# A change to a kernel

A Trainium2 kernel in Tile for eight cores. Each change is traced through the code before it is run; then its result is given, and at the end why.

## The inputs

From the reference program:

~~~python
kernel_name = 'mk_adaln_ffn_d1_seqx_r2_286705'
~~~

The reference program's inputs, by name, type and shape, before any split over the cores:

~~~text
x: bfloat16 [2, 2048, 512]
cond_1024: bfloat16 [2, 512]
L0_cond_Wx: bfloat16 [512, 512]
L0_cond_Wh: bfloat16 [512, 512]
L0_cond_b: bfloat16 [512]
L0_ffn_w1: bfloat16 [2048, 512]
L0_ffn_b1: bfloat16 [2048]
L0_ffn_w2: bfloat16 [512, 2048]
L0_ffn_b2: bfloat16 [512]
~~~

## The kernel

This version passes the check below. Lines that stand in the diff are not repeated here, as marked.

~~~python
# ... lines 1 to 3 stand in the diff
import concourse.tile as tile
from concourse import libnrt, mybir
from concourse.replica_groups import get_dma_mask_from_physical
F32 = mybir.dt.float32
F16 = mybir.dt.float16
BF16 = mybir.dt.bfloat16
# ... lines 10 to 31 stand in the diff
            pa = libnrt.PhysicalAddress.from_phys(first, node_id=arm.node_id_4)
            masks = [get_dma_mask_from_physical(phys(arm.logical - rank + r), first) for r in range(8)]
            cc.remote_dma(dst[:, rank, :], src, remote_sem=cc.sems[0], pid=pa.pnc, routing_id=pa.rid,
                          dma_engine_mask=masks[rank])
            if rank == 0:
                cc.wait_inc(cc.sems[0], sum(bin(m).count("1") for m in masks), acquire=[dst])
def kernel(tc, ins, outs):
    nc = tc.nc
    x, cond = ins["x"], ins["cond_1024"]
    Wx, Wh, rb = ins["L0_cond_Wx"], ins["L0_cond_Wh"], ins["L0_cond_b"]
    w1, b1, w2, b2 = ins["L0_ffn_w1"], ins["L0_ffn_b1"], ins["L0_ffn_w2"], ins["L0_ffn_b2"]
    out = outs[0]
# ... lines 44 to 313 stand in the diff
~~~

## The check

Each version is built for the chip and then run in the instruction-level simulator with its race detector on. The run must end, and the outputs must be finite and agree with the reference within bounds. A version can fail by a data race, a semaphore race, a deadlock, NaN or inf, wrong values, a read of memory that it has not written, or a refusal by the build. The simulator fills memory that was never written with NaN and refuses most reads of bytes that still belong to an earlier tile. Tile gives a tile its slot at its first write; tiles of one tag take their slots in the order in which the code first writes them, while other ready work may be reordered; a deadlock over slots is found when the kernel is built.

## Change 1, to the kernel above

~~~diff
--- before.py
+++ after.py
@@ -1,3 +1,4 @@
+import ml_dtypes
 import numpy as np
 from contextlib import ExitStack
 import concourse.bass as bass
@@ -10,22 +11,39 @@
 ALU = mybir.AluOpType
 ACTF = mybir.ActivationFunctionType
 AX = mybir.AxisListType
-PSUM = bass.MemoryType.PSUM
+ENG = mybir.EngineType
 W = 18
-L = 4
+L = 8
 S = W + L
 TOWN = 256
 C = TOWN // L
 CC = C + 1
 HC = -(-S // L)
-PITCH = CC + (CC % 2)
+NT = C + HC
+NR = 2 * NT
+PITCH = CC + 1
 GROUP = [list(range(8))]
+MAGIC = 12582912.0
 def input_shard_spec():
     cores = ("core_a", "core_b", "hbm")
     return {"L0_ffn_w1": (cores, None), "L0_ffn_w2": (cores, None)}
+def rank_tables():
+    t = np.zeros((8, NR, 2 * NR + 24), np.float32)
+    for r in range(8):
+        halo = float(r > 0)
+        for b in range(2):
+            for c in range(C):
+                t[r, b * C + c, b * NT + HC + c] = 1.0
+            for c in range(HC):
+                t[r, 2 * C + b * HC + c, b * NT + c] = halo
+            t[r, 0, NR + b * NT:NR + b * NT + HC] = halo
+            t[r, 0, NR + b * NT + HC:NR + (b + 1) * NT] = 1.0
+        for i in range(24):
+            t[r, i, 2 * NR + i] = 1.0 if i >= 8 else float(r == 0)
+    return t.astype(ml_dtypes.bfloat16)
 def send_to_first(tc, dst, src, stream):
     with tc.collective(replica_groups=GROUP, shared_outs=[dst], sems=1, stream=stream) as cc:
-        for arm in tc.SwitchCoreId([mybir.EngineType.Pool], n=512):
+        for arm in tc.SwitchCoreId([ENG.Pool], n=512):
             rank = arm.logical % 8
             phys = lambda n: libnrt.logical_to_physical_core_id(n, arm.node_id_4)
             first = phys(arm.logical - rank)
@@ -44,270 +62,364 @@
     es = ExitStack()
     with es:
         P = es.enter_context(tc.sbuf_pool(name="main", bufs=1))
-        hp = es.enter_context(tc.sbuf_pool(name="hist", bufs=3))
-        wp = es.enter_context(tc.sbuf_pool(name="work", bufs=2))
-        flags_np = np.zeros((8, 2), np.float32)
-        flags_np[1:, 0] = 1.0
-        flags_np[0, 1] = 1.0
-        flags_d = nc.inline_tensor(flags_np, name="rank_flags")
+        rn = ExitStack()
+        R = rn.enter_context(tc.sbuf_pool(name="rnn", bufs=1, reuse_waits="tile"))
+        hp = rn.enter_context(tc.sbuf_pool(name="hist", bufs=3, reuse_waits="tile"))
+        pp = rn.enter_context(tc.psum_pool(name="ring", bufs=1))
+        ring = [[pp.tile([128, 512], F32, name=f"ps{b}{i}") for i in range(3)] for b in range(2)]
+        tpp = pp.tile([128, 512], F32, name="tpp")
+        pop = pp.tile([128, 512], F32, name="pop")
+        es.enter_context(tc.manual_schedule())
+        tab_d = nc.inline_tensor(rank_tables(), name="rank_tables")
         eye_d = nc.inline_tensor(np.eye(128, dtype=np.float32), name="eye_f32")
-        pid = nc.sync.partition_id()
-        xv = x[:, :, :].rearrange("b (c j) d -> b c (j d)", j=L)
-        xo = P.tile([128, L, 512], BF16, name="xo")
-        halo = P.tile([2 * HC, L, 512], BF16, name="halo")
-        for b in range(2):
-            nc.sync.dma_start(
-                out=xo[b * C:(b + 1) * C, :, :].rearrange("p j d -> p (j d)"),
-                in_=xv[b, bass.ds(pid * C, C), :])
-        hoff = nc.s_assert_within(pid * C - HC * (pid > 0), 0, 7 * C)
-        for b in range(2):
-            nc.sync.dma_start(
-                out=halo[b * HC:(b + 1) * HC, :, :].rearrange("p j d -> p (j d)"),
-                in_=xv[b, bass.ds(hoff, HC), :])
-        flags = P.tile([128, 2], F32, name="flags")
-        nc.sync.dma_start(out=flags[:], in_=flags_d[bass.ds(pid, 1), :].broadcast_to([128, 2]))
-        wxs = P.tile([128, 4, 512], BF16, name="wxs")
-        whs = P.tile([128, 4, 512], BF16, name="whs")
-        nc.scalar.dma_start(out=wxs[:], in_=Wx[:, :].rearrange("(k p) h -> p k h", p=128))
-        nc.gpsimd.dma_start(out=whs[:], in_=Wh[:, :].rearrange("(k p) h -> p k h", p=128))
-        small = P.tile([28, 128], BF16, name="small")
-        nc.scalar.dma_start(out=small[0:4, :], in_=rb[:].rearrange("(m p) -> m p", p=128))
-        nc.scalar.dma_start(out=small[4:12, :], in_=cond[:, :].rearrange("b (k p) -> (b k) p", p=128))
-        nc.scalar.dma_start(out=small[12:28, :], in_=b1[:].rearrange("(m p) -> m p", p=128))
-        eye = P.tile([128, 128], F32, name="eye")
-        nc.scalar.dma_start(out=eye[:], in_=eye_d[:, :])
-        eyeb = P.tile([128, 128], BF16, name="eyeb")
-        nc.vector.tensor_copy(eyeb[:], eye[:])
-        eyeh = P.tile([128, 128], F16, name="eyeh")
-        nc.vector.tensor_copy(eyeh[:], eye[:])
-        w1s = P.tile([128, 2, 512], BF16, name="w1s")
-        nc.gpsimd.dma_start(out=w1s[:], in_=w1[:, :].rearrange("(h p) d -> p h d", p=128))
-        w2s = P.tile([64, 2048], BF16, name="w2s")
-        nc.gpsimd.dma_start(out=w2s[:], in_=w2[:, :])
-        b2s = P.tile([128, 512], BF16, name="b2s")
-        nc.gpsimd.dma_start(out=b2s[:], in_=b2[:].unsqueeze(0).broadcast_to([128, 512]))
-        xT = P.tile([128, 4, L, 128], BF16, name="xT")
-        xTh = P.tile([128, 4, L, 2 * HC], BF16, name="xTh")
-        xw = P.tile([128, 4, L, 2, HC + C], F32, name="xw")
-        smT = P.tile([128, 28], F32, name="smT")
-        h0T = P.tile([128, 8], BF16, name="h0T")
+        xo = R.tile([NR, L, 512], BF16, name="xo")
+        tab = R.tile([NR, 2 * NR + 24], BF16, name="tab")
+        wxs = R.tile([128, 4, 512], BF16, name="wxs")
+        whs = R.tile([128, 4, 512], BF16, name="whs")
+        small = R.tile([24, 128], BF16, name="small")
+        rbr = R.tile([1, 512], BF16, name="rbr")
         zero = P.tile([128, 512], BF16, name="zero")
         nc.vector.memset(zero[:], 0.0)
-        hfin = [P.tile([128, L, 4, PITCH], F16, name=f"hfin{b}") for b in range(2)]
-        hwarm = [P.tile([128, 4, PITCH], F16, name=f"hwarm{b}") for b in range(2)]
-        mxh = P.tile([128, 2 * L], F32, name="mxh")
-        msg1 = P.tile([128, 2], F32, name="msg1")
-        rn = ExitStack()
-        pp = rn.enter_context(tc.psum_pool(name="pro", bufs=1))
-        NB = 2
-        ps = [[pp.tile([128, 512], F32, name=f"ps{b}{i}") for i in range(NB)] for b in range(2)]
-        pt = rn.enter_context(tc.psum_pool(name="ptr", bufs=2))
-        px = rn.enter_context(tc.psum_pool(name="pxw", bufs=1))
-        tsm = pt.tile([128, 1024], BF16, name="tr")
-        nc.tensor.transpose(tsm[:, 0:28], small[:], eyeb[0:28, 0:28])
-        nc.vector.tensor_copy(smT[:], tsm[:, 0:28])
-        nc.vector.tensor_copy(h0T[:], tsm[:, 4:12])
+        eye = P.tile([128, 128], F32, name="eye")
+        nc.scalar.dma_start(out=wxs[:], in_=Wx[:, :].rearrange("(k p) h -> p k h", p=128))
+        nc.scalar.dma_start(out=rbr[:], in_=rb[:].unsqueeze(0))
+        nc.scalar.dma_start(out=whs[:], in_=Wh[:, :].rearrange("(k p) h -> p k h", p=128))
+        nc.scalar.dma_start(out=small[0:8, :], in_=cond[:, :].rearrange("b (k p) -> (b k) p", p=128))
+        nc.scalar.dma_start(out=small[8:24, :], in_=b1[:].rearrange("(m p) -> m p", p=128))
+        pid = nc.sync.partition_id()
+        xv = x[:, :, :].rearrange("b (c j) d -> b c j d", j=L)
+        hoff = nc.s_assert_within(pid * C - HC * (pid > 0), 0, 7 * C)
+        def load_x(lo, hi):
+            for b in range(2):
+                nc.sync.dma_start(out=xo[b * C:(b + 1) * C, lo:hi, :], in_=xv[b, bass.ds(pid * C, C), lo:hi, :])
+            for b in range(2):
+                nc.sync.dma_start(out=xo[2 * C + b * HC:2 * C + (b + 1) * HC, lo:hi, :],
+                                  in_=xv[b, bass.ds(hoff, HC), lo:hi, :])
+        J0 = (-S) % L
+        load_x(J0, L)
+        nc.sync.dma_start(out=tab[:], in_=tab_d[bass.ds(pid, 1), :, :].rearrange("o p f -> (o p) f"))
+        if J0:
+            load_x(0, J0)
+        w1s = R.tile([128, 2, 512], BF16, name="w1s")
+        nc.sync.dma_start(out=w1s[:], in_=w1[:, :].rearrange("(h p) d -> p h d", p=128))
+        w2s = R.tile([64, 2048], BF16, name="w2s")
+        nc.sync.dma_start(out=w2s[:], in_=w2[:, :])
+        nc.sync.dma_start(out=eye[:], in_=eye_d[:, :])
+        b2s = P.tile([128, 512], BF16, name="b2s")
+        nc.sync.dma_start(out=b2s[:], in_=b2[:].unsqueeze(0).broadcast_to([128, 512]))
+        xr = P.tile([128, 4, 512], BF16, name="xr")
         for b in range(2):
-            for i in range(NB):
-                nc.tensor.matmul(ps[b][i][:], lhsT=eyeb[:], rhs=zero[:], start=True, stop=True,
-                                 skip_group_check=True)
-        def project(j):
-            tp = pt.tile([128, 1024], BF16, name="tr")
+            nc.sync.dma_start(out=xr[:, 2 * b:2 * b + 2, :], in_=x[b, bass.ds(pid * TOWN, TOWN), :].rearrange(
+                "(g p) d -> p g d", p=128))
+        xT = [R.tile([128, 4, NR], BF16, name=f"xT{i}") for i in range(2)]
+        xw = R.tile([128, L, 4, 2, NT], F32, name="xw")
+        h0c = R.tile([128, 4, NR], BF16, name="h0c")
+        b1T = P.tile([128, 16], F32, name="b1T")
+        hfin = P.tile([128, L, 2, 4, PITCH], F16, name="hfin")
+        hwarm = P.tile([128, 2, 4, PITCH], F16, name="hwarm")
+        rmax = P.tile([128, 2, 4, C], F16, name="rmax")
+        eyeh = R.tile([128, 128], F16, name="eyeh")
+        nc.gpsimd.memset(h0c[:], 0.0)
+        for b in range(2):
+            for i in range(3):
+                for rep in range(2):
+                    nc.tensor.matmul(ring[b][i][:], lhsT=zero[:, 0:128], rhs=zero[:], start=True, stop=True,
+                                     skip_group_check=True)
+        order = [(s - S) % L for s in range(L)]
+        def turn(i):
             for k in range(4):
-                nc.tensor.transpose(tp[:, k * 128:(k + 1) * 128], xo[:, j, k * 128:(k + 1) * 128], eyeb[:])
-            for k in range(4):
-                nc.tensor.transpose(tp[:, 512 + k * 2 * HC:512 + (k + 1) * 2 * HC],
-                                    halo[:, j, k * 128:(k + 1) * 128], eyeb[0:2 * HC, 0:2 * HC])
-            nc.vector.tensor_copy(xT[:, :, j, :], tp[:, 0:512].rearrange("p (k t) -> p k t", k=4))
-            nc.vector.tensor_copy(xTh[:, :, j, :], tp[:, 512:512 + 8 * HC].rearrange("p (k t) -> p k t", k=4))
-            po = px.tile([128, 4, 128], F32, name="po")
-            ph = px.tile([128, 512], F32, name="ph")
+                nc.tensor.matmul(tpp[:, k * NR:(k + 1) * NR], lhsT=xo[:, order[i], k * 128:(k + 1) * 128],
+                                 rhs=tab[:, 0:NR], start=True, stop=True)
+            nc.vector.tensor_copy(xT[i % 2][:], tpp[:, 0:4 * NR].rearrange("p (k t) -> p k t", k=4))
+        def project(i):
+            j = order[i]
             for m in range(4):
+                o = pop[:, m * NR:(m + 1) * NR]
+                ms = slice(m * 128, (m + 1) * 128)
                 for k in range(4):
-                    nc.tensor.matmul(po[:, m, :], lhsT=wxs[:, k, m * 128:(m + 1) * 128], rhs=xT[:, k, j, :],
-                                     start=(k == 0), stop=(k == 3))
-            for m in range(4):
-                for k in range(4):
-                    nc.tensor.matmul(ph[:, m * 2 * HC:(m + 1) * 2 * HC], lhsT=wxs[:, k, m * 128:(m + 1) * 128],
-                                     rhs=xTh[:, k, j, :], start=(k == 0), stop=(k == 3))
-            for m in range(4):
-                nc.vector.tensor_scalar(
-                    out=xw[:, m, j, :, HC:], in0=po[:, m, :].rearrange("p (b c) -> p b c", b=2),
-                    scalar1=smT[:, m:m + 1], scalar2=None, op0=ALU.add)
-                nc.vector.tensor_scalar(
-                    out=xw[:, m, j, :, 0:HC],
-                    in0=ph[:, m * 2 * HC:(m + 1) * 2 * HC].rearrange("p (b c) -> p b c", b=2),
-                    scalar1=smT[:, m:m + 1], scalar2=flags[:, 0:1], op0=ALU.add, op1=ALU.mult)
-            if j == 0:
-                p0 = px.tile([128, 512], F32, name="ph")
-                for m in range(4):
+                    nc.tensor.matmul(o, lhsT=wxs[:, k, ms], rhs=xT[i % 2][:, k, :], start=(k == 0), stop=False)
+                if j == 0:
                     for k in range(4):
-                        nc.tensor.matmul(p0[:, m * 2:m * 2 + 2], lhsT=whs[:, k, m * 128:(m + 1) * 128],
-                                         rhs=h0T[:].rearrange("p (b k) -> p k b", b=2)[:, k, :],
-                                         start=(k == 0), stop=(k == 3))
-                nc.vector.scalar_tensor_tensor(
-                    out=xw[:, :, 0, :, HC], in0=p0[:, 0:8].rearrange("p (m b) -> p m b", m=4),
-                    scalar=flags[:, 1:2], in1=xw[:, :, 0, :, HC], op0=ALU.mult, op1=ALU.add)
-        def xslice(s, b):
+                        nc.tensor.matmul(o, lhsT=whs[:, k, ms], rhs=h0c[:, k, :], start=False, stop=False)
+                nc.tensor.matmul(o, lhsT=rbr[0:1, ms], rhs=tab[0:1, NR:2 * NR], start=False, stop=True)
+            nc.scalar.copy(xw[:, j].rearrange("p m b t -> p (m b t)"), pop[:, 0:4 * NR])
+        def xslice(s, b, half):
             t = s - S
             j = t % L
             off = (t - j) // L + HC
-            return xw[:, :, j, b, off:off + CC]
-        hcur = [None, None]
+            return xw[:, j, 2 * half:2 * half + 2, b, off:off + CC]
+        def bank(s, b, half):
+            return ring[b][(2 * s + half) % 3][:, 0:2 * CC].rearrange("p (m c) -> p m c", m=2)
+        def prefill(s, b, half):
+            nc.vector.tensor_copy(bank(s, b, half), xslice(s, b, half))
+        def state(s, b):
+            if s >= W:
+                return hfin[:, s - W, b]
+            if s == W - 1:
+                return hwarm[:, b]
+            return states[s, b][:]
+        states = {}
+        def step(s, b):
+            if s < W - 1:
+                states[s, b] = hp.tile([128, 4, PITCH], F16, name=f"h{b}")
+            new = state(s, b)
+            if s == 0:
+                for half in range(2):
+                    nc.scalar.activation(new[:, 2 * half:2 * half + 2, 1:], xslice(0, b, half), ACTF.Tanh)
+            else:
+                old = state(s - 1, b)
+                for kk in range(2):
+                    for m in range(4):
+                        for k in (2 * kk, 2 * kk + 1):
+                            nc.tensor.matmul(bank(s, b, m // 2)[:, m % 2, :], lhsT=whs[:, k, m * 128:(m + 1) * 128],
+                                             rhs=old[:, k, 1:], start=False, stop=(k == 3), skip_group_check=True)
+                        if kk == 1 and m % 2 == 1:
+                            half = m // 2
+                            nc.scalar.activation(new[:, 2 * half:2 * half + 2, 1:], bank(s, b, half), ACTF.Tanh)
+            if 0 < s < S - 1:
+                prefill(s + 1, b, 0)
+                prefill(s + 1, b, 1)
+            if W <= s < S - 1:
+                own = new[:, :, 2:]
+                if s == W:
+                    nc.gpsimd.tensor_copy(rmax[:, b], own)
+                else:
+                    nc.gpsimd.tensor_tensor(rmax[:, b], rmax[:, b], own, ALU.max)
+        msgw1 = R.tile([128, 1024 + 4], BF16, name="msgw1")
+        msgw2 = P.tile([128, 1024 + 128], BF16, name="msgw2")
+        wall1 = P.tile([128, 8, 1024 + 4], BF16, name="wall1")
+        wall2 = P.tile([128, 8, 1024 + 128], BF16, name="wall2")
+        am = R.tile([128, 4], F32, name="am")
+        inv = R.tile([128, 4], F32, name="inv")
+        sw = R.tile([128, 4], F32, name="sw")
+        w1q = R.tile([128, 2, 512], F16, name="w1q")
+        w2q = R.tile([64, 2048], F16, name="w2q")
+        def absmax(lo, n, src):
+            nc.vector.tensor_reduce(am[0:n, lo:lo + 1], src, AX.X, ALU.max, apply_absolute_value=True)
+            nc.vector.tensor_scalar(sw[0:n, lo:lo + 1], am[0:n, lo:lo + 1], 1e-8, 1.0 / 127.0, ALU.max, ALU.mult)
+            nc.vector.reciprocal(inv[0:n, lo:lo + 1], sw[0:n, lo:lo + 1])
+        def w1_prep(hh):
+            absmax(hh, 128, w1s[:, hh, :])
+            nc.gpsimd.tensor_scalar(w1q[:, hh, :], w1s[:, hh, :], inv[:, hh:hh + 1], 1536.0, ALU.mult, ALU.add)
+        def w1_turn(hh):
+            t = tpp[:].bitcast(F16).rearrange("p (k f) -> p k f", k=4)
+            for k in range(4):
+                nc.tensor.transpose(t[:, k, hh * 128:(hh + 1) * 128], w1q[:, hh, k * 128:(k + 1) * 128], eyeh[:])
+        def w1_out(q):
+            nc.vector.tensor_scalar(msgw1[:, q * 256:(q + 1) * 256], tpp[:].bitcast(F16)[:, q * 256:(q + 1) * 256],
+                                    1536.0, None, ALU.subtract)
+        def gather(dst, src, stream):
+            with tc.collective(replica_groups=GROUP, shared_outs=[dst], sems=1, stream=stream) as cc:
+                inc = cc.remote_dma_broadcast_einops(dst, src, remote_sem=cc.sems[0], repeat="R p f -> S p R f")
+                cc.wait_inc(cc.sems[0], inc, acquire=[dst])
+        def w1_send():
+            nc.vector.tensor_copy(msgw1[:, 1024:1028].bitcast(F32), sw[:, 0:2])
+            gather(wall1[:], msgw1[:], "w1")
+        def w2_prep():
+            absmax(2, 64, w2s[:])
+            nc.gpsimd.tensor_scalar(w2q[:], w2s[:], inv[0:64, 2:3], 1536.0, ALU.mult, ALU.add)
+        def w2_turn(q):
+            t = pop[:].bitcast(F16).rearrange("p (f d) -> p f d", f=16)
+            for fb in range(4 * q, 4 * q + 4):
+                nc.tensor.transpose(t[:, fb, :], w2q[:, fb * 128:(fb + 1) * 128], eyeh[0:64, 0:64])
+        def w2_out(q):
+            nc.vector.tensor_scalar(msgw2[:, q * 256:(q + 1) * 256], pop[:].bitcast(F16)[:, q * 256:(q + 1) * 256],
+                                    1536.0, None, ALU.subtract)
+        def w2_scale():
+            nc.tensor.transpose(tpp[:, 0:64], sw[0:64, 2:3].broadcast_to([64, 128]), eye[0:64, 0:64])
+            nc.vector.tensor_copy(msgw2[:, 1024:1152].bitcast(F32), tpp[:, 0:64])
+        extra = {
+            7: [lambda: nc.gpsimd.tensor_copy(eyeh[:], eye[:]), lambda: w1_prep(0)],
+            8: [lambda: w1_prep(1)],
+            10: [lambda: w1_turn(0)],
+            11: [lambda: w1_turn(1), lambda: w1_out(0)],
+            12: [lambda: w1_out(1)],
+            13: [lambda: w1_out(2)],
+            14: [lambda: w1_out(3)],
+            15: [w1_send],
+            16: [w2_prep],
+            19: [lambda: w2_turn(0), lambda: w2_turn(1)],
+            20: [lambda: w2_out(0)],
+            21: [lambda: w2_turn(2), lambda: w2_turn(3), lambda: w2_out(1)],
+            22: [lambda: w2_out(2)],
+            23: [lambda: w2_out(3)],
+            24: [w2_scale],
+        }
+        turn(0)
+        turn(1)
+        project(0)
+        nc.tensor.matmul(pop[:, 0:24], lhsT=small[:], rhs=tab[0:24, 2 * NR:2 * NR + 24], start=True, stop=True)
+        nc.vector.tensor_copy(h0c[:].rearrange("p k (b t) -> p k b t", b=2)[:, :, :, HC],
+                              pop[:, 0:8].rearrange("p (b k) -> p k b", b=2))
+        nc.vector.tensor_copy(b1T[:], pop[:, 8:24])
         for s in range(S):
-            if s < L:
-                project((s - S) % L)
-            for b in range(2):
-                if s >= W:
-                    ho = hfin[b][:, s - W, :, 0:CC]
-                elif s == W - 1:
-                    ho = hwarm[b][:, :, 0:CC]
-                else:
-                    ht = hp.tile([128, 4, PITCH], F16, name=f"h{b}")
-                    ho = ht[:, :, 0:CC]
-                if s == 0:
-                    nc.scalar.activation(ho, xslice(s, b), ACTF.Tanh)
-                else:
-                    pst = ps[b][s % NB]
-                    pv = pst[:, 0:4 * CC].rearrange("p (m c) -> p m c", m=4)
-                    nc.vector.tensor_copy(pv, xslice(s, b))
-                    for m in range(4):
-                        for k in range(4):
-                            nc.tensor.matmul(pv[:, m, :], lhsT=whs[:, k, m * 128:(m + 1) * 128],
-                                             rhs=hcur[b][:, k, :], start=False, stop=(k == 3),
-                                             skip_group_check=True)
-                    nc.scalar.activation(ho, pv, ACTF.Tanh)
-                hcur[b] = ho
-                if s >= W:
-                    nc.vector.tensor_reduce(mxh[:, (s - W) * 2 + b:(s - W) * 2 + b + 1], hfin[b][:, s - W, :, 1:CC],
-                                            AX.XY, ALU.max)
-        dv = P.tile([128, 2, 4, C], F32, name="dv")
-        for b in range(2):
-            nc.vector.tensor_tensor(dv[:, b], hwarm[b][:, :, 1:CC], hfin[b][:, L - 1, :, 0:C], ALU.subtract)
-        nc.vector.tensor_reduce(msg1[:, 1:2], dv[:].rearrange("p b m c -> p (b m c)"), AX.X, ALU.max, apply_absolute_value=True)
-        nc.vector.tensor_reduce(msg1[:, 0:1], mxh[:], AX.X, ALU.max)
-        MS = 1024 + 1024 + 4 + 128
-        msg = P.tile([128, MS], BF16, name="msg")
-        wall = P.tile([128, 8, MS], BF16, name="wall")
-        am = P.tile([128, 4], F32, name="am")
-        inv = P.tile([128, 4], F32, name="inv")
-        for hh in range(2):
-            nc.vector.tensor_reduce(am[:, hh:hh + 1], w1s[:, hh, :], AX.X, ALU.max, apply_absolute_value=True)
-        nc.vector.tensor_reduce(am[0:64, 2:3], w2s[:], AX.X, ALU.max, apply_absolute_value=True)
-        sw = P.tile([128, 4], F32, name="sw")
-        for lo, hi, n in ((0, 2, 128), (2, 3, 64)):
-            nc.vector.tensor_scalar(sw[0:n, lo:hi], am[0:n, lo:hi], 1e-8, 1.0 / 127.0, ALU.max, ALU.mult)
-            nc.vector.reciprocal(inv[0:n, lo:hi], sw[0:n, lo:hi])
-        w1q = P.tile([128, 2, 512], F16, name="w1q")
-        for hh in range(2):
-            nc.vector.tensor_scalar(w1q[:, hh, :], w1s[:, hh, :], inv[:, hh:hh + 1], 1536.0, ALU.mult, ALU.add)
-        w2q = P.tile([64, 2048], F16, name="w2q")
-        nc.vector.tensor_scalar(w2q[:], w2s[:], inv[0:64, 2:3], 1536.0, ALU.mult, ALU.add)
-        t1 = pt.tile([128, 4, 256], F16, name="tr")
-        for hh in range(2):
-            for k in range(4):
-                nc.tensor.transpose(t1[:, k, hh * 128:(hh + 1) * 128], w1q[:, hh, k * 128:(k + 1) * 128], eyeh[:])
-        nc.vector.tensor_scalar(msg[:, 0:1024], t1[:].rearrange("p k f -> p (k f)"), 1536.0, None, ALU.subtract)
-        t2 = pt.tile([128, 16, 64], F16, name="tr")
-        for fb in range(16):
-            nc.tensor.transpose(t2[:, fb, :], w2q[:, fb * 128:(fb + 1) * 128], eyeh[0:64, 0:64])
-        nc.vector.tensor_scalar(msg[:, 1024:2048], t2[:].rearrange("p k f -> p (k f)"), 1536.0, None, ALU.subtract)
-        nc.vector.tensor_copy(msg[:, 2048:2052].bitcast(F32), sw[:, 0:2])
-        t3 = px.tile([128, 64], F32, name="ph")
-        nc.tensor.transpose(t3[:], sw[0:64, 2:3].broadcast_to([64, 128]), eye[0:64, 0:64])
-        nc.vector.tensor_copy(msg[:, 2052:2180].bitcast(F32), t3[:])
-        with tc.collective(replica_groups=GROUP, shared_outs=[wall[:]], sems=1, stream="w") as cc:
-            inc = cc.remote_dma_broadcast_einops(wall[:], msg[:], remote_sem=cc.sems[0], repeat="R p f -> S p R f")
-            cc.wait_inc(cc.sems[0], inc, acquire=[wall[:]])
-        def global_max(msgt, n, pool, name):
+            step(s, 0)
+            if s + 2 < L:
+                turn(s + 2)
+            if s + 1 < L:
+                project(s + 1)
+            step(s, 1)
+            if s == 0:
+                for b in range(2):
+                    for half in range(2):
+                        prefill(1, b, half)
+            for f in extra.get(s, []):
+                f()
+        msg1 = P.tile([128, 2], F32, name="msg1")
+        nc.vector.tensor_reduce(msg1[:, 0:1], rmax[:].rearrange("p b m c -> p (b m c)"), AX.X, ALU.max)
+        nc.vector.tensor_reduce(msg1[:, 1:2], hfin[:, L - 1, :, :, 2:].rearrange("p b m c -> p (b m) c"), AX.XY, ALU.max)
+        rn.close()
+        fp = es.enter_context(tc.psum_pool(name="ffn", bufs=6, reuse_waits="tile"))
+        gp = es.enter_context(tc.psum_pool(name="gmx", bufs=1, reuse_waits="tile"))
+        F = es.enter_context(tc.sbuf_pool(name="ffns", bufs=1, reuse_waits="tile"))
+        wp = es.enter_context(tc.sbuf_pool(name="work", bufs=3, reuse_waits="tile"))
+        warm = gp.tile([128, 512], F32, name="warm")
+        def keep_warm(n):
+            for i in range(n):
+                nc.tensor.matmul(warm[:], lhsT=zero[:, 0:128], rhs=zero[:], start=True, stop=True,
+                                 skip_group_check=True)
+        def global_max(msgt, n, name):
             allm = P.tile([128, 8, n], F32, name=f"allm{name}")
-            with tc.collective(replica_groups=GROUP, shared_outs=[allm[:]], sems=1, stream=name) as cc:
-                inc = cc.remote_dma_broadcast_einops(allm[:], msgt[:], remote_sem=cc.sems[0],
-                                                     repeat="R p f -> S p R f")
-                cc.wait_inc(cc.sems[0], inc, acquire=[allm[:]])
-            red = P.tile([128, n], F32, name=f"red{name}")
-            nc.vector.tensor_reduce(red[:], allm[:].rearrange("p r n -> p n r"), AX.X, ALU.max)
-            res = P.tile([128, n], F32, name=f"res{name}")
-            tp = pool.tile([128, n, 128], F32, name="gm")
-            for i in range(n):
-                nc.tensor.transpose(tp[:, i, :], red[:, i:i + 1].broadcast_to([128, 128]), eye[:])
+            gather(allm[:], msgt, name)
+            return allm
+        def spread(col, name):
+            tp = gp.tile([128, 128], F32, name="gm")
+            res = P.tile([128, 1], F32, name=f"res{name}")
+            nc.tensor.transpose(tp[:], col.broadcast_to([128, 128]), eye[:])
             nc.vector.tensor_reduce(res[:], tp[:], AX.X, ALU.max)
             return res
-        rn.close()
-        fp = es.enter_context(tc.psum_pool(name="ffn", bufs=4, reuse_waits="tile"))
-        gp = es.enter_context(tc.psum_pool(name="gmx", bufs=1, reuse_waits="tile"))
-        g1 = global_max(msg1, 2, gp, "g1")
+        allm1 = global_max(msg1[:], 2, "g1")
+        gather(wall2[:], msgw2[:], "w2")
+        keep_warm(5)
+        red1 = P.tile([128, 1], F32, name="red1")
+        nc.vector.tensor_reduce(red1[:], allm1[:].rearrange("p r n -> p (r n)"), AX.X, ALU.max)
+        g1 = spread(red1[:], "g1")
+        keep_warm(3)
         s1 = P.tile([128, 1], F32, name="s1")
         i1 = P.tile([128, 1], F32, name="i1")
-        nc.vector.tensor_scalar(s1[:], g1[:, 0:1], 1e-8, 1.0 / 255.0, ALU.max, ALU.mult)
+        nc.vector.tensor_scalar(s1[:], g1[:], 1e-8, 1.0 / 255.0, ALU.max, ALU.mult)
         nc.vector.reciprocal(i1[:], s1[:])
-        q1a = P.tile([128, 4, L, 2, C], F16, name="q1a")
-        q1 = P.tile([128, 4, L, 2, C], BF16, name="q1")
-        for b in range(2):
-            for j in range(L):
-                nc.vector.tensor_scalar(q1a[:, :, j, b, :], hfin[b][:, j, :, 1:CC], i1[:], 1024.0, ALU.mult, ALU.add)
+        q1a = F.tile([128, 4, L * 2, C], F16, name="q1a")
+        q1 = F.tile([128, 4, L * 2 * C], BF16, name="q1")
         for k in range(4):
-            nc.vector.tensor_scalar(q1[:, k], q1a[:, k], 1024.0, 1024.0, ALU.max, ALU.subtract)
-        MAGIC = 12582912.0
-        sw1 = wall[:, :, 2048:2052].bitcast(F32)
+            nc.vector.tensor_scalar(q1a[:, k], hfin[:, :, :, k, 2:].rearrange("p j b c -> p (j b) c"), i1[:], 1024.0,
+                                    ALU.mult, ALU.add)
+            nc.vector.tensor_scalar(q1[:, k], q1a[:, k].rearrange("p g c -> p (g c)"), 1024.0, 1024.0, ALU.max,
+                                    ALU.subtract)
+        sw1 = wall1[:, :, 1024:1028].bitcast(F32)
         sc1 = P.tile([128, 16], F32, name="sc1")
         nc.vector.tensor_scalar(sc1[:].rearrange("p (r h) -> p r h", r=8), sw1, s1[:], None, ALU.mult)
         bq1 = P.tile([128, 16], F32, name="bq1")
         r1 = P.tile([128, 16], F32, name="r1")
         nc.vector.reciprocal(r1[:], sc1[:])
-        nc.vector.tensor_tensor(bq1[:], smT[:, 12:28], r1[:], ALU.mult)
+        nc.vector.tensor_tensor(bq1[:], b1T[:], r1[:], ALU.mult)
         nc.vector.tensor_scalar(bq1[:], bq1[:], MAGIC, MAGIC, ALU.add, ALU.subtract)
         nc.vector.tensor_tensor(bq1[:], bq1[:], sc1[:], ALU.mult)
-        h1 = P.tile([128, 16, 512], F32, name="h1")
-        mx2 = P.tile([128, 16], F32, name="mx2")
-        for fb in range(16):
-            R, hh = fb // 2, fb % 2
+        msg2 = P.tile([128, 2], F32, name="msg2")
+        dv = F.tile([128, 8, C], F32, name="dv")
+        nc.gpsimd.tensor_tensor(dv[:], hwarm[:, :, :, 2:].rearrange("p b m c -> p (b m) c"),
+                                hfin[:, L - 1, :, :, 1:CC].rearrange("p b m c -> p (b m) c"), ALU.subtract)
+        h1 = F.tile([128, 16, 512], F32, name="h1")
+        vmax = P.tile([128, 17], F32, name="vmax")
+        def mm1(pf, fb, k, lo=0, hi=512):
+            r, hh = fb // 2, fb % 2
+            nc.tensor.matmul(pf[:, lo:hi], lhsT=wall1[:, r, k * 256 + hh * 128:k * 256 + hh * 128 + 128],
+                             rhs=q1[:, k, lo:hi], start=(k == 0), stop=(k == 3))
+        def out1(pf, fb, col, lo=0, hi=512):
+            nc.scalar.activation(h1[:, fb, lo:hi], pf[:, lo:hi], ACTF.Relu, bias=bq1[:, fb:fb + 1],
+                                 scale=sc1[:, fb:fb + 1])
+            nc.vector.tensor_reduce(vmax[:, col:col + 1], pf[:, lo:hi], AX.X, ALU.max)
+        pfs = [fp.tile([128, 512], F32, name="pf") for _ in range(4)]
+        for k in range(4):
+            for fb in range(4):
+                mm1(pfs[fb], fb, k)
+        for fb in range(4):
+            out1(pfs[fb], fb, fb)
+        sw2 = wall2[:, :, 1024:1152].bitcast(F32)
+        sw2f = F.tile([128, 512], F32, name="sw2f")
+        ub = F.tile([128, 512], F32, name="ub")
+        for fb in range(4, 15):
             pf = fp.tile([128, 512], F32, name="pf")
             for k in range(4):
-                nc.tensor.matmul(pf[:], lhsT=wall[:, R, k * 256 + hh * 128:k * 256 + hh * 128 + 128],
-                                 rhs=q1[:, k].rearrange("p j b c -> p (j b c)"), start=(k == 0), stop=(k == 3))
-            nc.scalar.activation(h1[:, fb, :], pf[:], ACTF.Relu, bias=bq1[:, fb:fb + 1], scale=sc1[:, fb:fb + 1])
-            nc.vector.tensor_reduce(mx2[:, fb:fb + 1], h1[:, fb, :], AX.X, ALU.max)
-        msg2 = P.tile([128, 1], F32, name="msg2")
-        nc.vector.tensor_reduce(msg2[:], mx2[:], AX.X, ALU.max)
-        g2 = global_max(msg2, 1, gp, "g2")
+                mm1(pf, fb, k)
+            out1(pf, fb, fb)
+            if fb == 8:
+                nc.vector.tensor_reduce(msg2[:, 1:2], dv[:].rearrange("p g c -> p (g c)"), AX.X, ALU.max,
+                                        apply_absolute_value=True)
+            if fb == 12:
+                nc.gpsimd.tensor_copy(sw2f[:].rearrange("p (r h) -> p r h", r=8), sw2)
+                nc.vector.reciprocal(ub[:], sw2f[:])
+                nc.gpsimd.tensor_tensor(ub[:], ub[:], b2s[:], ALU.mult)
+        pfl = [fp.tile([128, 512], F32, name="pf") for _ in range(2)]
+        for half in range(2):
+            for k in range(4):
+                mm1(pfl[half], 15, k, half * 256, half * 256 + 256)
+            if half == 0:
+                vv = P.tile([128, 17], F32, name="vv")
+                nc.vector.tensor_tensor(vv[:, 0:15], vmax[:, 0:15], sc1[:, 0:15], ALU.mult)
+                nc.vector.tensor_tensor(vv[:, 0:15], vv[:, 0:15], bq1[:, 0:15], ALU.add)
+            out1(pfl[half], 15, 15 + half, half * 256, half * 256 + 256)
+        nc.vector.tensor_scalar(vv[:, 15:17], vmax[:, 15:17], sc1[:, 15:16], bq1[:, 15:16], ALU.mult, ALU.add)
+        nc.vector.tensor_reduce(msg2[:, 0:1], vv[:], AX.X, ALU.max)
+        allm2 = global_max(msg2[:], 2, "g2")
+        keep_warm(5)
+        red2 = P.tile([128, 2], F32, name="red2")
+        nc.vector.tensor_reduce(red2[:], allm2[:].rearrange("p r n -> p n r"), AX.X, ALU.max)
+        g2 = spread(red2[:, 0:1], "g2")
+        keep_warm(3)
         s2 = P.tile([128, 1], F32, name="s2")
         i2 = P.tile([128, 1], F32, name="i2")
         nc.vector.tensor_scalar(s2[:], g2[:], 1e-8, 1.0 / 255.0, ALU.max, ALU.mult)
         nc.vector.reciprocal(i2[:], s2[:])
-        q2 = P.tile([128, 16, 512], BF16, name="q2")
-        sc2 = P.tile([128, 512], F32, name="sc2")
-        bq2 = P.tile([128, 512], F32, name="bq2")
-        xb = P.tile([128, L, 512], F32, name="xb")
-        for j in range(L):
+        c1024 = P.tile([128, 1], F32, name="c1024")
+        nc.gpsimd.memset(c1024[:], 1024.0)
+        q2 = F.tile([128, 4, 16, 128], BF16, name="q2")
+        xb = F.tile([128, 4, 512], F32, name="xb")
+        bq2 = F.tile([128, 512], F32, name="bq2")
+        gath = P.tile([128, 4, 8, 512], BF16, name="gath")
+        nc.gpsimd.memset(gath[:], 0.0)
+        def quant2(g):
+            b, c0 = g // 2, g % 2
             for q in range(4):
-                qa = wp.tile([128, 4, 128], F16, name="qa")
-                nc.vector.tensor_scalar(qa[:], h1[:, q * 4:q * 4 + 4, j * 128:(j + 1) * 128], i2[:], 1024.0,
-                                        ALU.mult, ALU.add)
-                nc.vector.tensor_scalar(q2[:, q * 4:q * 4 + 4, j * 128:(j + 1) * 128], qa[:], 1024.0, None, ALU.subtract)
-            if j == 0:
-                sw2 = wall[:, :, 2052:2180].bitcast(F32)
-                nc.gpsimd.tensor_scalar(sc2[:].rearrange("p (r h) -> p r h", r=8), sw2, s2[:], None, ALU.mult)
-                r2 = P.tile([128, 512], F32, name="r2")
-                nc.vector.reciprocal(r2[:], sc2[:])
-                nc.gpsimd.tensor_tensor(bq2[:], b2s[:], r2[:], ALU.mult)
-                nc.gpsimd.tensor_scalar(bq2[:], bq2[:], MAGIC, MAGIC, ALU.add, ALU.subtract)
-                nc.gpsimd.tensor_tensor(bq2[:], bq2[:], sc2[:], ALU.mult)
-                for jj in range(L):
-                    nc.gpsimd.tensor_tensor(xb[:, jj, :], xo[:, jj, :], bq2[:], ALU.add)
-        gath = P.tile([128, L, 8, 512], BF16, name="gath")
-        nc.gpsimd.memset(gath[:], 0.0)
-        ob = P.tile([128, L, 512], BF16, name="ob")
-        outv = out[:, :, :].rearrange("b (r c j) d -> j b c r d", r=8, j=L)
-        for j in range(L):
-            po2 = fp.tile([128, 512], F32, name="pf")
+                src = h1[:, 4 * q:4 * q + 4, :].rearrange("p f (j b c) -> p f b c j", j=L, b=2)[
+                    :, :, b, c0 * 16:c0 * 16 + 16, :]
+                qa = wp.tile([128, 4, 16, 8], F16, name="qa")
+                if g == 0 and q % 2 == 1:
+                    for f in range(4):
+                        nc.vector.tensor_scalar(qa[:, f], src[:, f], i2[:], 1024.0, ALU.mult, ALU.add)
+                else:
+                    for f in range(4):
+                        nc.scalar.activation(qa[:, f], src[:, f], ACTF.Identity, bias=c1024[:], scale=i2[:])
+                nc.vector.tensor_scalar(q2[:, g, 4 * q:4 * q + 4, :], qa[:].rearrange("p f c j -> p f (c j)"), 1024.0,
+                                        None, ALU.subtract)
+        def mm2(po, g, lo=0, hi=512):
             for fb in range(16):
-                nc.tensor.matmul(po2[:], lhsT=q2[:, fb, j * 128:(j + 1) * 128],
-                                 rhs=wall[:, :, 1024 + fb * 64:1024 + fb * 64 + 64],
-                                 start=(fb == 0), stop=(fb == 15))
+                nc.tensor.matmul(po[:, lo:hi], lhsT=q2[:, g, fb, :],
+                                 rhs=wall2[:, lo // 64:hi // 64, fb * 64:fb * 64 + 64], start=(fb == 0), stop=(fb == 15))
+        def out2(po, g, lo=0, hi=512):
             ot = wp.tile([128, 512], F32, name="ot")
-            nc.vector.tensor_tensor(ot[:], po2[:], sc2[:], ALU.mult)
-            nc.vector.tensor_tensor(ob[:, j, :], ot[:], xb[:, j, :], ALU.add)
-            send_to_first(tc, gath[:, j], ob[:, j, :], f"o{j}")
-            for b in range(2):
-                (nc.sync if b == 0 else nc.scalar).dma_start(out=outv[j, b], in_=gath[b * C:(b + 1) * C, j])
+            ob = wp.tile([128, 512], BF16, name="ob")
+            nc.vector.scalar_tensor_tensor(out=ot[:, lo:hi], in0=po[:, lo:hi], scalar=s2[:], in1=sw2f[:, lo:hi],
+                                           op0=ALU.mult, op1=ALU.mult)
+            nc.vector.tensor_tensor(ob[:, lo:hi], ot[:, lo:hi], xb[:, g, lo:hi], ALU.add)
+            send_to_first(tc, gath[:, g, :, lo:hi], ob[:, lo:hi], f"o{g}{lo}")
+            b, c0 = g // 2, g % 2
+            outv = out[b, :, lo:hi].rearrange("(r h p) d -> h p r d", r=8, p=128)[c0]
+            nc.sync.dma_start(out=outv, in_=gath[:, g, :, lo:hi])
+        quant2(0)
+        nc.gpsimd.tensor_scalar(bq2[:], ub[:], i2[:], MAGIC, ALU.mult, ALU.add)
+        nc.gpsimd.tensor_scalar(bq2[:], bq2[:], MAGIC, s2[:], ALU.subtract, ALU.mult)
+        nc.gpsimd.tensor_tensor(bq2[:], bq2[:], sw2f[:], ALU.mult)
+        for g in range(4):
+            nc.gpsimd.tensor_tensor(xb[:, g, :], xr[:, g, :], bq2[:], ALU.add)
+        for g in range(4):
+            if g < 3:
+                po = fp.tile([128, 512], F32, name="pf")
+                mm2(po, g)
+                quant2(g + 1)
+                out2(po, g)
+            else:
+                for half in range(2):
+                    po = fp.tile([128, 512], F32, name="pf")
+                    mm2(po, g, half * 256, half * 256 + 256)
+                    out2(po, g, half * 256, half * 256 + 256)
~~~

### Trace

1. The diff, in order.
- Constants: L 4→8, hence S=26, C=32, CC=33, HC=4, NT=36, NR=72, PITCH=34. `rank_tables` is new.
- Pools: `rnn`, `hist` and PSUM `ring` (6 ring banks, `tpp`, `pop`), plus `manual_schedule`.
- Loads: `xo` [72,8,512], `tab` [72,168], weights, `small` [24,128], `rbr`, `xr`.
- `turn` and `project` write `xT[i%2]` and `xw[:, j]` through `tpp` and `pop`.
- The recurrence gets `bank`, `prefill`, `state` and `step`, with `hfin`, `hwarm` and `rmax`.
- Weight quantising is spread over steps by `extra`; gathers go to `wall1` and `wall2`.
- The FFN gets `keep_warm`, `spread`, the `mm1`/`out1` split, `quant2`, `mm2` and `out2`.

2. Shapes of the load. Own rows take partitions 0..63 and halo rows 64..71, which fills all 72. `tab` columns are 0..71 selection, 72..143 bias mask and 144..167 small. `hoff` is 32·pid−4 for pid>0, up to 220, inside 7C=224. `load_x(6, 8)` and then `load_x(0, 6)` cover every j. The shapes agree.

3. `turn(i)`: four outputs of 72 columns give 288 fp32 columns, inside one bank. K=72 on both operands. The groups run one after another with `start=True`. The Trainium skill's PSUM page says that a start clears the bits of the whole bank, not its data; each group finishes before the next opens, so finished sums stay.

4. Banks of the recurrence. Does `start=False` add to the VectorE seed? The zero matmuls write 512 columns on 128 partitions of each ring bank, so all bits are set. VectorE writes do not change them, as the Trainium skill's PSUM page states. No later start touches these banks during the recurrence, and the seeds are therefore added to.

5. Rotation of banks. Step s=1 uses (2)%3=2 and (3)%3=0. Its prefill for s=2 takes banks 1 and 2. Bank 2 was half 0 of s=1, and the prefill follows its tanh in the code; the dependency on the tile orders them. Step s=25 has no prefill, since `0 < s < S - 1`.

6. Slices. s=0: t=−26, j=6, off=0, range 0..32. s=18: t=−8, j=0, off=3. s=25: t=−1, j=7, off=3, range 3..35. All lie inside NT=36. Own columns start at index 2 of PITCH 34, giving 32. `hwarm` 2: against `hfin` 1:33 compares the same chunk.

7. Who writes `xw[:, j]` before each prefill? `order = [(s - S) % L ...]` is 6,7,0,1,2,3,4,5, so project(0) writes j=6, project(1) writes j=7 and project(2) writes j=0. Before the loop, only `turn(0)`, `turn(1)` and `project(0)` are called.

8. Trip s=0: `step(0, 0)` reads xw j=6, which is written. Then come `turn(2)` and `project(1)`, writing j=7. `step(0, 1)` reads j=6. The four `prefill(1, b, half)` calls read j=7, written. This trip closes.

9. Trip s=1: `step(1, 0)` comes first. It runs its matmuls and tanh, then `if 0 < s < S - 1:` with s=1 is true, so `prefill(2, 0, 0)` and `prefill(2, 0, 1)` are issued. `xslice(2, 0, half)` has t=−24, j=0, off=1 and reads `xw[:, 0, 2*half:2*half+2, 0, 1:34]`. Only after this call does the trip reach `turn(3)` and `project(2)`, the sole writer of `xw[:, 0]`.

10. Could something else have filled those bytes? `xw` has no memset, and the only writer is `nc.scalar.copy(xw[:, j]...` in `project`. By then it has run for j=6 and j=7. The old code wrote `project((s - S) % L)` at the head of trip s, before its reads. Could scheduling put project(2) ahead? The dependency comes from code order: the read stands before the write, so the write waits for the read. The suspicion holds.

11. Batch half b=1 at s=1: `step(1, 1)` follows `project(2)`, so its prefill reads written data. Only b=0 is affected. A middle trip, s=3: `step(3, 0)` prefills s=4, j=2, written by project(4), which comes after it. The same fault recurs for s=1..6. At s=7 the prefill reads s=8, j=6, written before the loop.

12. What the read returns. `xw` lies in pool `rnn`, opened near the start with no earlier pool closed, so its bytes were never another tile's and hold the fill, NaN. The tile already has its slot from project(0), so no missing-slot refusal appears. If nothing refuses the read, the copy takes these bytes as the seed for `ring[0][1]` and `ring[0][2]`, to which the matmuls add, and tanh at s=2 writes `h0`, which then feeds every later step of batch 0.

13. An earlier refusal by the build? PSUM is 8 banks in the first phase; later `ffn` has 6 and `gmx` has `warm` and `gm`, 8 again. SBUF: about 82 KiB in `main`, about 71 KiB in `ffns`, 12 KiB in `work`, well under 208 KiB. GpSimd operands (`rmax`, `w1q`, `dv`, `ub`, `xb`) are all SBUF. VectorE ops take at most one PSUM tensor.

14. Small matmul: `pop[:, 0:24]` has K=24 rows of `small` and of `tab`. `h0c` is filled before project(2) uses it, and the memset precedes it. Weight gathers: `wall1` and `wall2` are each written by one collective and waited on with `acquire`. `msg2` column 1 is written at fb==8 and column 0 after the split tile. None of these comes before the fault in step 9.

15. Forecast: the certain fault on every schedule is the one-step-early prefill for b=0 at s=1..6. It is a read of never-written `xw` bytes. NaN on the way is the likelier form; a report as an unwritten read is the near alternative.

Verdict before the run: it produces NaN or inf (chance of passing: 4 in 100).

### Result

The version was refused by the build.

~~~text
AssertionError: tensor_tensor on nc.gpsimd: max with in0 dt.float16, in1 dt.float16 and out dt.float16 has no Pool-engine datapath: with a floating-point out the Pool engine runs only pow, or add, subtract and mult on floating-point inputs (neuron-cc: NCC_IBIR766 "the Pool engine only supports pow/add/subtract/mult for float TensorTensor", or NCC_IXCG966 / NCC_IXCG083 when in0 is a 32- or 64-bit integer); use nc.vector.tensor_tensor
~~~

## Trying a fix

The message names a `tensor_tensor` on `nc.gpsimd` with `max`, both inputs and the output float16. The call is `nc.gpsimd.tensor_tensor(rmax[:, b], rmax[:, b], own, ALU.max)`, added in `step`: `rmax` and `hfin` are F16. It is first built at s=19, since s=18 takes the copy branch. The other printed GpSimd `tensor_tensor` calls only add, subtract or multiply. The maximum must run on an engine that has it, and VectorE is the one the message names. A second fault waits behind it, found in steps 9 to 11: `step(s, 0)` prefills s+1 before `project(s + 1)` writes its `xw` slice. `project(s + 1)` must precede `step(s, 0)`; its `xT` is already filled by `turn(s + 1)` one trip earlier or before the loop.

~~~diff
--- before.py
+++ after.py
@@ -185,5 +185,5 @@
                     nc.gpsimd.tensor_copy(rmax[:, b], own)
                 else:
-                    nc.gpsimd.tensor_tensor(rmax[:, b], rmax[:, b], own, ALU.max)
+                    nc.vector.tensor_tensor(rmax[:, b], rmax[:, b], own, ALU.max)
         msgw1 = R.tile([128, 1024 + 4], BF16, name="msgw1")
         msgw2 = P.tile([128, 1024 + 128], BF16, name="msgw2")
@@ -254,9 +254,9 @@
         nc.vector.tensor_copy(b1T[:], pop[:, 8:24])
         for s in range(S):
+            if s + 1 < L:
+                project(s + 1)
             step(s, 0)
             if s + 2 < L:
                 turn(s + 2)
-            if s + 1 < L:
-                project(s + 1)
             step(s, 1)
             if s == 0:
~~~

VectorE takes the float16 maximum, and every prefill now follows the projection that writes its slice. `project(s + 1)` now precedes `turn(s + 2)`, which writes the other `xT` buffer, and both `pop` reads before the loop precede `project(1)`. No tile or bank is added. The remaining risk is a fault that the early refusal hid: the new collectives, the reuse of the space of `rnn`, or another operand rule. A pass is somewhat likelier than not. Chance of passing: 64 in 100.

The patched version passed the check.

The run confirms that the build accepts the two edits together and that the outputs agree in the simulator; the patched version was not run on a chip. It cures both faults, though neither hunk was tested alone. The maximum leaves GpSimd for VectorE, and `project(s + 1)` now stands ahead of `step(s, 0)` instead of between the batches. The early prefill of batch 0 could instead have moved behind `project(s + 1)`. Three reads of `pop` stand before the loop, not two: the copy inside `project(0)` is the third, and it too precedes `project(1)`.

## Why change 1 failed

The deciding rule comes from the message: with a floating-point output, a two-tensor Pool operation may be only pow, add, subtract or mult. Before the change the maximum of each step was a `tensor_reduce` on `nc.vector`, and the two-tensor Pool calls used only `ALU.mult` and `ALU.add`, which the rule allows.

The second fault has the rule that a read that stands in the code ahead of the only writer of its bytes gets them unwritten, as the write then waits for the read. The old loop was safe because it called `project((s - S) % L)` at the head of the trip that read the slice.

On a chip. The build refuses this version, so no program exists and nothing reaches a chip.

The trace in hindsight. Step 13 went wrong. It closed the GpSimd operands with "(`rmax`, `w1q`, `dv`, `ub`, `xb`) are all SBUF", checking memory only and never operation against dtype. The line with `ALU.max` was printed, and it was the one two-tensor Pool call whose operation is not subtract, mult or add.

Steps 9 to 11 found a second fault by reading, which the refused build could not reach. Step 11 gave its range as s=1..6, which matches `s + 1 < L` with L=8. The patched version removes it by the order of calls, but no run showed it alone.

The last sentence of step 14 is too wide: the small matmul and the writes of `h0c` do stand ahead of the loop, though they are sound.

Step 15 and the verdict gave this runtime fault as the result, though any refusal by the build comes before it.

To carry over. When a change adds elementwise work on `nc.gpsimd`, check each call's operation together with its operand dtypes, not only its memory: a `tensor_tensor` there with a floating-point output and an operation other than pow, add, subtract or mult, such as `ALU.max`, is refused at build, ahead of any fault that needs a run.
